# A change to a kernel

A Trainium2 kernel in Tile for eight cores. Each change is traced through the code before it is run; then its result is given, and at the end why.

## The reference

~~~python
import numpy as np
import jax
import jax.numpy as jnp
def _softmax(x, axis=-1):
    return jax.nn.softmax(x, axis=axis)
def _gelu(x):
    return jax.nn.gelu(x, approximate=True)
def _silu(x):
    return jax.nn.silu(x)
def _sigmoid(x):
    return jax.nn.sigmoid(x)
def _layernorm(x, axis=-1, eps=1e-5):
    m = jnp.mean(x, axis=axis, keepdims=True)
    v = jnp.var(x, axis=axis, keepdims=True)
    return (x - m) / jnp.sqrt(v + eps)
def _scatter_add(tgt, idx, src, axis=0):
    return tgt.at[idx].add(src)
def _segment_sum(src, seg, n):
    return jax.ops.segment_sum(src, seg, n)
kernel_name = 'mk_metaformer_d1_conv_nchw256_f18715'
def setup_float32(seed: int = 0):
    np.random.seed(seed)
    _w = jnp.asarray
    def _rec_inputs():
        import jax
        import jax.numpy as jnp
        _gk = jax.random.key(0)
        x = -0.000929 + 1 * jax.random.normal(jax.random.fold_in(_gk, 1), (1, 256, 64, 64), jnp.float32)
        return x
    x = _rec_inputs()
    def _L0_conv_setup():
        import jax, jax.numpy as jnp
        import numpy as np
        N_FEAT = 256
        NUM_HEADS = 8
        EPS = 1e-12
        def _l2norm(t):
            n = jnp.linalg.norm(t, axis=-1, keepdims=True)
            return t / jnp.maximum(n, EPS)
        key = jax.random.key(0)
        k1, k2, k3 = jax.random.split(key, 3)
        b, c, h, w = (1, N_FEAT, 64, 64)
        x = jax.random.normal(k1, (b, c, h, w), dtype=jnp.float32)
        w_qkv = jax.random.normal(k2, (3 * c, c), dtype=jnp.float32) * (1.0 / np.sqrt(c))
        w_proj = jax.random.normal(k3, (c, c), dtype=jnp.float32) * (1.0 / np.sqrt(c))
        temperature = jnp.ones((NUM_HEADS, 1, 1), dtype=jnp.float32)
        return {'x': x, 'w_qkv': w_qkv, 'w_proj': w_proj, 'temperature': temperature}
    _L0_conv_all = _L0_conv_setup()
    _L0_conv_in = {k: v for k, v in _L0_conv_all.items() if k in ('w_qkv', 'w_proj', 'temperature', )}
    del _L0_conv_all
    def _L0_ffn_setup():
        import jax, jax.numpy as jnp
        import numpy as np
        N_EXPERTS = 8
        TOP_K = 2
        key = jax.random.key(0)
        ks = jax.random.split(key, 5)
        B, T, C, E, H = (8, 2048, 256, 8, 682)
        scale = 1.0 / np.sqrt(C)
        return {'x': jax.random.normal(ks[0], (B, T, C), dtype=jnp.float32), 'router_w': jax.random.normal(ks[1], (E, C), dtype=jnp.float32) * scale, 'w1': jax.random.normal(ks[2], (E, H, C), dtype=jnp.float32) * scale, 'w2': jax.random.normal(ks[3], (E, C, H), dtype=jnp.float32) * (1.0 / np.sqrt(H)), 'w3': jax.random.normal(ks[4], (E, H, C), dtype=jnp.float32) * scale}
    _L0_ffn_all = _L0_ffn_setup()
    _L0_ffn_in = {k: v for k, v in _L0_ffn_all.items() if k in ('router_w', 'w1', 'w2', 'w3', )}
    del _L0_ffn_all
    return {
        "x": x,
        "L0_conv_w_qkv": _L0_conv_in["w_qkv"],
        "L0_conv_w_proj": _L0_conv_in["w_proj"],
        "L0_conv_temperature": _L0_conv_in["temperature"],
        "L0_ffn_router_w": _L0_ffn_in["router_w"],
        "L0_ffn_w1": _L0_ffn_in["w1"],
        "L0_ffn_w2": _L0_ffn_in["w2"],
        "L0_ffn_w3": _L0_ffn_in["w3"],
    }
def reference_float32(x, L0_conv_w_qkv, L0_conv_w_proj, L0_conv_temperature, L0_ffn_router_w, L0_ffn_w1, L0_ffn_w2, L0_ffn_w3):
    import jax
    import jax.numpy as jnp
    def _L0_conv_ref(x, w_qkv, w_proj, temperature):
        import jax, jax.numpy as jnp
        import numpy as np
        N_FEAT = 256
        NUM_HEADS = 8
        EPS = 1e-12
        def _l2norm(t):
            n = jnp.linalg.norm(t, axis=-1, keepdims=True)
            return t / jnp.maximum(n, EPS)
        b, c, h, w = x.shape
        heads = temperature.shape[0]
        d = c // heads
        hw = h * w
        xf = x.reshape(b, c, hw)
        qkv = jnp.einsum('oc,bcs->bos', w_qkv, xf)
        qkv = qkv.reshape(b, 3, heads, d, hw)
        q, k, v = (qkv[:, 0], qkv[:, 1], qkv[:, 2])
        q = jnp.swapaxes(q, -2, -1)
        k = jnp.swapaxes(k, -2, -1)
        v = jnp.swapaxes(v, -2, -1)
        q = _l2norm(q)
        k = _l2norm(k)
        attn = jnp.einsum('bhsd,bhtd->bhst', q, k) * temperature[None]
        attn = jax.nn.softmax(attn, axis=-1)
        out = jnp.einsum('bhst,bhtd->bhsd', attn, v)
        out = out.transpose(0, 2, 1, 3).reshape(b, c, h, w)
        out = jnp.einsum('oc,bchw->bohw', w_proj, out)
        return out
    def _L0_ffn_ref(x, router_w, w1, w2, w3):
        import jax, jax.numpy as jnp
        import numpy as np
        N_EXPERTS = 8
        TOP_K = 2
        B, T, C = x.shape
        flat = x.reshape(-1, C)
        logits = flat @ router_w.T
        probs = jax.nn.softmax(logits, axis=-1)
        topk_probs, topk_idx = jax.lax.top_k(probs, TOP_K)
        topk_probs = topk_probs / (jnp.sum(topk_probs, axis=-1, keepdims=True) + 1e-09)
        onehot = jax.nn.one_hot(topk_idx, N_EXPERTS, dtype=flat.dtype)
        gates = jnp.einsum('nk,nke->ne', topk_probs, onehot)
        h1 = jnp.einsum('nc,ehc->neh', flat, w1)
        h3 = jnp.einsum('nc,ehc->neh', flat, w3)
        h = jax.nn.silu(h1) * h3
        y = jnp.einsum('neh,ech->nec', h, w2)
        out = jnp.einsum('ne,nec->nc', gates, y)
        return out.reshape(B, T, C)
    def _gn(v, G=32, eps=1e-5):
        B_, C_, H_, W_ = v.shape
        g = v.reshape(B_, G, C_ // G, H_, W_)
        m = jnp.mean(g, axis=(2, 3, 4), keepdims=True)
        s = jnp.var(g, axis=(2, 3, 4), keepdims=True)
        return ((g - m) / jnp.sqrt(s + eps)).reshape(v.shape)
    def _ln_c(v, eps=1e-6):
        m = jnp.mean(v, axis=1, keepdims=True)
        s = jnp.var(v, axis=1, keepdims=True)
        return (v - m) / jnp.sqrt(s + eps)
    def _ln_t(v, eps=1e-5):
        m = jnp.mean(v, axis=-1, keepdims=True)
        s = jnp.var(v, axis=-1, keepdims=True)
        return (v - m) / jnp.sqrt(s + eps)
    def _to_tokens(v):
        B_, C_, H_, W_ = v.shape
        return v.reshape(B_, C_, H_ * W_).transpose(0, 2, 1)
    def _from_tokens(t, like):
        B_, C_, H_, W_ = like.shape
        return t.transpose(0, 2, 1).reshape(B_, C_, H_, W_)
    x = x + _L0_conv_ref(_ln_c(x), L0_conv_w_qkv, L0_conv_w_proj, L0_conv_temperature)
    t = _to_tokens(x)
    t = t + _L0_ffn_ref(_ln_t(t), L0_ffn_router_w, L0_ffn_w1, L0_ffn_w2, L0_ffn_w3)
    x = _from_tokens(t, x)
    return x
_drawn_inputs = setup_float32
def setup_float32(seed=0):
    import zlib
    import numpy as np
    out = dict(_drawn_inputs(seed))
    spreads = {'L0_conv_temperature': (1.0, 0.2)}
    factors = {}
    for name, (base, spread) in spreads.items():
        noise = np.random.default_rng([zlib.crc32(name.encode()), seed]).standard_normal(out[name].shape)
        drawn = base * np.exp(spread * noise) if base else spread * noise
        out[name] = jnp.asarray(drawn.astype(out[name].dtype))
    for name, factor in factors.items():
        out[name] = (out[name] * factor).astype(out[name].dtype)
    return out
def setup_inputs():
    return {k: jnp.asarray(v).astype(jnp.bfloat16) for k, v in setup_float32(0).items()}
def reference(**inputs):
    out = reference_float32(**{k: v.astype(jnp.float32) for k, v in inputs.items()})
    return jax.tree.map(lambda v: v.astype(jnp.bfloat16), out)
~~~

## The kernel

This version passes the check below. Parts that the changes do not touch are left out, as marked.

~~~python
import numpy as np
import concourse.bass as bass
import concourse.tile as tile
from concourse import mybir
from concourse.masks import make_identity
F32 = mybir.dt.float32
I32 = mybir.dt.int32
BF = mybir.dt.bfloat16
ALU = mybir.AluOpType
ACT = mybir.ActivationFunctionType
AX = mybir.AxisListType
ONE2 = float(np.frombuffer(np.uint32(0x3F803F80).tobytes(), np.float32)[0])
P = 128
C = 256
S = 4096
NT = S // P
D = 32
E = 8
H = 682
HP = 768
HT = HP // P
WF = 4 * HP + HT * C
TSAFE = 30.0
CAP = 64
GROUPS = [list(range(8))]
GT = 8
def input_shard_spec():
    return {}
def kernel(tc, ins, outs):
# ... lines 30 to 52 left out
    ):
        qx = big.tile([P, S], BF, name="qx")
        kx = big.tile([P, S], BF, name="kx")
        qkv = big.tile([P, NT, 161], BF, name="qkv")
        wmine = big.tile([P, WF], BF, name="wmine")
        xown = big.tile([P, 2, 16, D], BF, name="xown")
        wex = big.tile([P, E, WF], BF, name="wex")
        wq_nat = const.tile([96, C], BF, name="wq_nat")
        t_sb = const.tile([P, 1], BF, name="t_sb")
        tf = const.tile([P, 1], F32, name="tf")
        wp_nat = const.tile([P, 2, C], BF, name="wp_nat")
        tall = const.tile([1, E], BF, name="tall")
        flag = const.tile([1, 1], I32, name="flag")
        ovf = const.tile([1, 8], F32, name="ovf")
        ovr = const.tile([1, E, 8], F32, name="ovr")
        tri = const.tile([P, P], BF, name="tri")
        iota = const.tile([P, CAP], F32, name="iota")
        r_nat = const.tile([E, C], BF, name="r_nat")
        ident = const.tile([P, P], BF, name="ident")
        ident32 = const.tile([P, P], F32, name="ident32")
        wall = const.tile([P, 2, 97], BF, name="wall")
        onesc = const.tile([P, 1], BF, name="onesc")
        warm = const.tile([P, 512], BF, name="warm")
        dum = const.tile([P, 1], F32, name="dum")
        wpT = const.tile([P, 2, C], BF, name="wpT")
        rT = const.tile([P, 2, E], F32, name="rT")
        with tc.sbuf_pool(name="xp", bufs=1) as xp:
            x_sb = xp.tile([P, 2, S], BF, name="x_sb")
            xsq = xp.tile([P, 2, S], BF, name="xsq")
            w2n = xp.tile([P, 2, HP], BF, name="w2n")
            w3n = xp.tile([P, HT, C], BF, name="w3n")
            w1n = xp.tile([P, HT, C], BF, name="w1n")
# ... lines 85 to 93 left out
            HM = 5 * P
# ... lines 95 to 113 left out
            tabs = small.tile([1, 2], F32, name="tabs")
# ... lines 115 to 122 left out
            wps = ps_m.tile([P, 512], F32, name="m")
            for i in range(16):
                nc.tensor.matmul(wps[:], lhsT=warm[:, 0:P], rhs=warm[:], start=True, stop=True)
            wsum = small.tile([96, 1], F32, name="wsum")
            nc.vector.reduce_sum(wsum[:], wq_nat[:], axis=AX.X)
            wmean = small.tile([96, 1], F32, name="wmean")
            nc.vector.tensor_scalar(out=wmean[:], in0=wsum[:], scalar1=1.0 / C, scalar2=None, op0=ALU.mult)
            wcen = small.tile([96, C], BF, name="wcen")
            nc.vector.tensor_scalar(out=wcen[:], in0=wq_nat[:], scalar1=wmean[:], scalar2=None, op0=ALU.subtract)
            wtp = ps_av.tile([P, 2, 96], BF, name="wtp", tag="av")
# ... lines 133 to 140 left out
            def order_after(inst, before):
                tc.add_manual_dep(inst.ins, before.ins.name, mybir.DependencyInfo(mybir.DependencyClass.NoSync, mybir.DependencyReason.SCHED_ONLY), reason="engine order")
            xr = x_sb[:].rearrange("p k (h c j) -> p k j h c", j=16, h=2)
            xqr = xsq[:].rearrange("p k (h c j) -> p k j h c", j=16, h=2)
            def rsqrt(y, v, n, shape):
                sh = small.tile([P] + shape, I32, name="sh")
                nc.vector.tensor_scalar(out=sh[0:n], in0=v.bitcast(I32), scalar1=1, scalar2=None, op0=ALU.logical_shift_right)
                nc.vector.tensor_scalar(out=y.bitcast(I32), in0=sh[0:n], scalar1=-1.0, scalar2=1597463007.0, op0=ALU.mult, op1=ALU.add)
                yy = small.tile([P] + shape, F32, name="yy")
                for _ in range(2):
                    nc.vector.tensor_tensor(out=yy[0:n], in0=y, in1=y, op=ALU.mult)
                    nc.vector.scalar_tensor_tensor(out=yy[0:n], in0=yy[0:n], scalar=-0.5, in1=v, op0=ALU.mult, op1=ALU.mult)
                    nc.vector.scalar_tensor_tensor(out=y, in0=yy[0:n], scalar=1.5, in1=y, op0=ALU.add, op1=ALU.mult)
            def qkv_group(g, after=None):
                gp = [ps_h.tile([P, 4, P], F32, name="h")[:] for _ in range(2)]
                sqt = work.tile([P, GT, 2, 32], F32, name="sqt")
                n2 = small.tile([P, GT, 2], F32, name="n2")
                sm = small.tile([P, GT, 2], F32, name="sm")
# ... lines 159 to 171 left out
                m2 = small.tile([P, GT], F32, name="m2")
                nc.vector.tensor_tensor(out=m2[:], in0=sm[:, :, 0], in1=sm[:, :, 0], op=ALU.mult)
                var = small.tile([P, GT], F32, name="var")
                nc.vector.tensor_tensor(out=var[:], in0=sm[:, :, 1], in1=m2[:], op=ALU.subtract)
                nf = small.tile([P, GT, 3], F32, name="nf")
                nc.vector.tensor_scalar(out=nf[:, :, 2], in0=var[:], scalar1=0.0, scalar2=1e-6, op0=ALU.max, op1=ALU.add)
                nc.vector.scalar_tensor_tensor(out=nf[:, :, 0:2], in0=nf[:, :, 2:3].broadcast_to([P, GT, 2]), scalar=1e-24, in1=n2[:], op0=ALU.mult, op1=ALU.max)
                f = small.tile([P, GT, 3], F32, name="f")
                if g == 0:
                    rf = small.tile([P, GT, 3], F32, name="rf")
# ... lines 182 to 195 left out
                tk = (ps_av.tile([P, GT * P], BF, name="tk", tag="av") if g == 0 else ps_m.tile([P, GT * P], BF, name="m"))
                if g == 0:
                    tq = ps_m.tile([P, GT * P], BF, name="m")
# ... lines 199 to 210 left out
            def q_rows(g):
                c0 = g * GT * P
                tq = ps_m.tile([P, GT * P], BF, name="m")
                for i in range(GT):
                    nc.tensor.transpose(tq[:, i * P:(i + 1) * P], qkv[:, g * GT + i, 0:P], ident[:])
                nc.vector.tensor_scalar(out=qx[:, c0:c0 + GT * P], in0=tq[:], scalar1=tf[:], scalar2=None, op0=ALU.mult)
            def attention(j0, nr, hooks={}, split=(0, 0), guard=False):
                sc = nr * 256
                tb = max(1, 1024 // sc)
                qk_mm = []
                av = ps_av.tile([P, 2 * nr, 33], F32, name="av")
                def scores(t):
                    if t in hooks:
                        hooks[t](qk_mm)
                    sp = ps_s.tile([P, tb, sc], F32, name="sp")
                    for b in range(tb):
                        for h0 in range(0, sc, 512):
                            w = min(512, sc - h0)
                            o = j0 * 256 + h0
                            if guard:
                                r, pos = slice(0, 64), (0, 0)
                            elif split[0] <= t < split[1]:
                                p0 = 64 * (h0 // 512 % 2)
                                r, pos = slice(p0, p0 + 64), (p0, 0)
                            else:
                                r, pos = slice(0, P), (0, 0)
                            mm = nc.tensor.matmul(sp[:, b, h0:h0 + w], lhsT=kx[r, (t + b) * P:(t + b + 1) * P], rhs=qx[r, o:o + w], start=True, stop=True, tile_position=pos)
                        qk_mm.append(mm)
                    return sp
                ahead = [scores(0), scores(tb)]
                for t in range(0, NT, tb):
                    sp = ahead.pop(0)
                    pt = ptp.tile([P, tb, sc], BF, name="pt")
                    nc.scalar.activation(pt[:], sp[:], ACT.Exp, scale=1.0 if guard or split[0] <= t < split[1] else 0.5)
                    if t + 2 * tb < NT:
                        ahead.append(scores(t + 2 * tb))
                    for b in range(tb):
                        for s in range(2 * nr):
                            nc.tensor.matmul(av[:, s, :], lhsT=pt[:, b, s * P:(s + 1) * P], rhs=qkv[:, t + b, 128:161],
                                             start=(t + b == 0 and s == 0), stop=(t + b == NT - 1), skip_group_check=True)
                rc = small.tile([P, 2 * nr], F32, name="rc")
                nc.vector.reciprocal(rc[:], av[:, :, 32])
                a_sb = work.tile([P, 2, nr, D], BF, name="a_sb")
                for half in range(2):
                    nc.vector.tensor_tensor(
                        out=a_sb[:, half, :, :], in0=av[:].rearrange("p (j h) d -> p j h d", h=2)[:, :, half, 0:32],
                        in1=rc[:].rearrange("p (j h) -> p j h", h=2)[:, :, half].unsqueeze(2).broadcast_to([P, nr, 32]), op=ALU.mult)
                return a_sb
            def weights_prep():
                for k in range(2):
                    tp = ps_m.tile([P, 2, P], BF, name="m")
# ... lines 262 to 264 left out
                rn32 = small.tile([E, C], F32, name="rn32")
                nc.vector.tensor_copy(rn32[:], r_nat[:])
                rsum = small.tile([E, 1], F32, name="rsum")
                nc.vector.reduce_sum(rsum[:], rn32[:], axis=AX.X)
                nc.vector.tensor_scalar(out=rsum[:], in0=rsum[:], scalar1=1.0 / C, scalar2=None, op0=ALU.mult)
                nc.vector.tensor_scalar(out=rn32[:], in0=rn32[:], scalar1=rsum[:], scalar2=None, op0=ALU.subtract)
                tpr = ps_m.tile([P, 2, E], F32, name="m")
                for k in range(2):
                    nc.tensor.transpose(tpr[:, k, :], rn32[:, k * P:(k + 1) * P], ident32[0:E, 0:E])
                nc.vector.tensor_copy(rT[:], tpr[:])
                for wi, wn in enumerate((w1n, w3n)):
                    tp = ps_s.tile([P, 2 * HP], BF, name="sp")
                    for k in range(2):
                        for t in range(HT):
                            nc.tensor.transpose(tp[:, k * HP + t * P:k * HP + (t + 1) * P], wn[:, t, k * P:(k + 1) * P], ident[:])
                    o = wi * 2 * HP
                    if wi == 0:
                        nc.scalar.activation(wmine[:, o:o + 2 * HP], tp[:], ACT.Copy)
                    else:
                        nc.vector.tensor_copy(wmine[:, o:o + 2 * HP], tp[:])
                tp = ps_s.tile([P, 2 * HP], BF, name="sp")
                for t in range(HT):
                    for k in range(2):
                        nc.tensor.transpose(tp[:, t * C + k * P:t * C + (k + 1) * P], w2n[:, k, t * P:(t + 1) * P], ident[:])
                nc.vector.tensor_copy(wmine[:, 4 * HP:], tp[:])
                with tc.collective(replica_groups=GROUPS, shared_outs=[wex[:]], sems=1) as cc:
                    (sem,) = cc.sems
                    inc = cc.remote_dma_broadcast_einops(wex[:], wmine[:], remote_sem=sem, repeat="R p f -> S p R f")
                    cc.wait_inc(sem, inc, acquire=[wex[:]])
            qkv_group(0)
            weights_prep()
            prev = attention(0, 4, {1: lambda q: qkv_group(1, q[0]), 8: lambda q: qkv_group(2, q[4]), 16: lambda q: qkv_group(3, q[12])}, (0, NT))
            for g in range(1, NT // GT):
                q_rows(g)
        with tc.sbuf_pool(name="late", bufs=2) as late:
            def norm_route(pm, tag, lhs_a, lhs_x, n, x1name, dense=True):
                def pt_(shape, dt=F32):
                    return pm.tile(shape, dt, name="m", tag=tag)
                x1 = pt_([P, C])
                for k in range(2):
                    nc.tensor.matmul(x1[0:n, k * P:(k + 1) * P], lhsT=lhs_x(k), rhs=ident[:], start=(k == 0), stop=False, skip_group_check=True)
                for half in range(2):
                    nc.tensor.matmul(x1[0:n, :], lhsT=lhs_a(half), rhs=wpT[:, half, :], start=False, stop=(half == 1), skip_group_check=True)
                acc = late.tile([P, C], F32, name=x1name, bufs=4 if x1name == "acc4" else 1)
                nc.vector.tensor_copy(acc[0:n], x1[0:n, :])
                bs = small.tile([P, 6], F32, name="bs")
                nc.vector.bn_stats(bs[0:n], x1[0:n, :])
                tps = pt_([P, 2, P])
                for k in range(2):
                    nc.tensor.transpose(tps[:, k, 0:n], acc[0:n, k * P:(k + 1) * P], ident32[0:n, 0:n])
                tc32 = late.tile([P, 2, P], F32, name="tc32", bufs=1)
                nc.vector.tensor_copy(tc32[:, :, 0:n], tps[:, :, 0:n])
                mv = small.tile([P, 2], F32, name="mv")
                nc.vector.bn_aggr(mv[0:n], bs[0:n])
                ve = small.tile([P, 1], F32, name="ve")
                nc.vector.tensor_scalar(out=ve[0:n], in0=mv[0:n, 1:2], scalar1=1e-5, scalar2=None, op0=ALU.add)
                lg = pt_([P, E])
                for k in range(2):
                    nc.tensor.matmul(lg[0:n], lhsT=tc32[:, k, 0:n], rhs=rT[:, k, :], start=(k == 0), stop=(k == 1))
                l = small.tile([P, E], F32, name="l")
                nc.vector.tensor_copy(l[0:n], lg[0:n])
                mx = small.tile([P, 8], F32, name="mx")
                nc.vector.max(mx[0:n], l[0:n])
                if not dense:
                    mk = small.tile([P, E], BF, name="mk")
                    nc.vector.tensor_scalar(out=mk[0:n], in0=l[0:n], scalar1=mx[0:n, 1:2], scalar2=None, op0=ALU.is_ge)
                rs = small.tile([P, 1], F32, name="rs")
                rsqrt(rs[0:n], ve[0:n], n, [1])
                ls = small.tile([P, E], F32, name="ls")
                nc.vector.tensor_scalar(out=ls[0:n], in0=l[0:n], scalar1=mx[0:n, 0:1], scalar2=rs[0:n], op0=ALU.subtract, op1=ALU.mult)
                ex = small.tile([P, E], F32, name="ex")
                zz = small.tile([P, 1], F32, name="zz")
                nc.scalar.activation(ex[0:n], ls[0:n], ACT.Exp, accum_out=zz[0:n])
                if dense:
                    tt = late.tile([P, C], F32, name="tt", bufs=1)
                    nc.vector.tensor_scalar(out=tt[0:n], in0=acc[0:n], scalar1=mv[0:n, 0:1], scalar2=rs[0:n], op0=ALU.subtract, op1=ALU.mult)
                    tpb = pt_([P, 2, P])
                    for k in range(2):
                        nc.tensor.transpose(tpb[:, k, 0:n], tt[0:n, k * P:(k + 1) * P], ident32[0:n, 0:n])
                    tcb = late.tile([P, 2, P], BF, name="tcb")
                    nc.vector.tensor_copy(tcb[:, :, 0:n], tpb[:, :, 0:n])
                else:
                    tcb = late.tile([P, C], BF, name="ttb", bufs=4)
                    nc.vector.tensor_scalar(out=tcb[0:n], in0=acc[0:n], scalar1=mv[0:n, 0:1], scalar2=rs[0:n], op0=ALU.subtract, op1=ALU.mult)
                em = small.tile([P, E], F32, name="em")
                s2 = small.tile([P, 1], F32, name="s2")
                nc.vector.scalar_tensor_tensor(out=em[0:n], in0=l[0:n], scalar=mx[0:n, 1:2], in1=ex[0:n], op0=ALU.is_ge, op1=ALU.mult, accum_out=s2[0:n])
                den = small.tile([P, 1], F32, name="den")
                nc.vector.scalar_tensor_tensor(out=den[0:n], in0=zz[0:n], scalar=1e-9, in1=s2[0:n], op0=ALU.mult, op1=ALU.add)
                rd = small.tile([P, 1], F32, name="rd")
                nc.vector.reciprocal(rd[0:n], den[0:n])
                gt = small.tile([P, E], F32, name="gt")
                nc.vector.tensor_scalar(out=gt[0:n], in0=em[0:n], scalar1=rd[0:n], scalar2=None, op0=ALU.mult)
                if dense:
                    return acc, tcb, gt
                gb = small.tile([P, E], BF, name="gb", bufs=4)
                nc.vector.tensor_copy(gb[0:n], gt[0:n])
                return acc, tcb, gb, mk
            def route(c, a_sb):
                tok = slice(4 * c, 4 * c + 4)
                acc, ttb, gb, mk = norm_route(
                    ps_m, "m", lambda half: a_sb[:, half, :, :].rearrange("p j d -> p (j d)"),
                    lambda k: xown[:, k, tok, :].rearrange("p j d -> p (j d)"), P, "acc4", dense=False)
                ps = ps_m.tile([P, 2, E], F32, name="m")
                nc.tensor.matmul(ps[:, 0, :], lhsT=tri[:], rhs=mk[:], start=True, stop=True)
                nc.tensor.matmul(ps[0:1, 1, :], lhsT=onesc[:], rhs=mk[:], start=True, stop=True)
                pm = small.tile([P, E], F32, name="pm")
                nc.vector.scalar_tensor_tensor(out=pm[:], in0=ps[:, 0, :], scalar=1.0, in1=mk[:], op0=ALU.add, op1=ALU.mult)
                dm = late.tile([P, E, CAP], BF, name="dm")
                nc.vector.tensor_tensor(out=dm[:], in0=iota[:].unsqueeze(1).broadcast_to([P, E, CAP]), in1=pm[:].unsqueeze(2).broadcast_to([P, E, CAP]), op=ALU.is_equal)
                cm = small.tile([1, 1], F32, name="cm")
                nc.vector.tensor_reduce(out=cm[:], in_=ps[0:1, 1, :], axis=AX.X, op=ALU.max)
                nc.vector.tensor_scalar(out=ovf[:, c + 1:c + 2], in0=cm[:], scalar1=float(CAP), scalar2=None, op0=ALU.is_gt)
                return dict(c=c, acc=acc, ttb=ttb, gb=gb, dm=dm)
            def dispatch(st):
                dm, gb = st["dm"], st["gb"]
                pair = [dm[:, 2 * g:2 * g + 2, :].rearrange("p e c -> p (e c)") for g in range(E // 2)]
                xg = late.tile([P, 2, 2, 2, P], BF, name="xg", bufs=2)
                for g2 in range(2):
                    xp_ = ps_h.tile([P, 2, 2, P], F32, name="h")
                    for g in range(2):
                        for k in range(2):
                            nc.tensor.matmul(xp_[:, g, k, :], lhsT=st["ttb"][:, k * P:(k + 1) * P], rhs=pair[2 * g2 + g], start=True, stop=True)
                    nc.vector.tensor_copy(xg[:, g2], xp_[:])
                tp = ps_m.tile([P, E // 2, P], BF, name="m")
                for g in range(E // 2):
                    nc.tensor.transpose(tp[:, g, :], pair[g], ident[:])
                dt = late.tile([P, E // 2, P], BF, name="dt")
                nc.vector.tensor_copy(dt[:], tp[:])
                gp = ps_m.tile([P, E // 2, 2], F32, name="m")
                for g in range(E // 2):
                    nc.tensor.matmul(gp[:, g, :], lhsT=pair[g], rhs=gb[:, 2 * g:2 * g + 2], start=True, stop=True)
                gs = small.tile([P, E // 2], F32, name="gsl")
                for i in range(2):
                    pl = slice(i * CAP, (i + 1) * CAP)
                    nc.vector.tensor_scalar(out=gs[pl], in0=gp[pl, :, i], scalar1=0.5, scalar2=None, op0=ALU.mult)
                ysb = late.tile([P, E // 2, C], BF, name="ysb", bufs=1)
                st.update(xg=xg, dt=dt, gs=gs, ysb=ysb)
            def experts(st, wide, junk=None):
                gs, ysb, xg = st["gs"], st["ysb"], st["xg"]
                for g in range(E // 2):
                    hTs = []
                    for i in range(2):
                        e = 2 * g + i
                        hT = late.tile([P, HT, CAP], BF, name="hT", bufs=4)
                        hTs.append(hT)
                        for t0, nt, pool in ([(0, HT, ps_s)] if wide and i else [(0, 3, ps_h), (3, 3, ps_h)]):
                            if pool is ps_s:
                                hf = ps_s.tile([P, 2, 512], F32, name="sp")
                                hh = hf[:, :, 0:nt * CAP].rearrange("p a (i c) -> p a i c", i=nt)
                            else:
                                hh = ps_h.tile([P, 2, nt, CAP], F32, name="h")[:]
                            for a in range(2):
                                for t in range(nt):
                                    for k in range(2):
                                        o = (2 * a + k) * HP + (t0 + t) * P
                                        nc.tensor.matmul(hh[:, a, t, :], lhsT=wex[:, e, o:o + P], rhs=xg[:, g // 2, g % 2, k, i * CAP:(i + 1) * CAP], start=(k == 0), stop=(k == 1))
                            if wide:
                                for _ in range(nt // 3):
                                    nc.tensor.matmul(junk[:], lhsT=warm[:, 0:P], rhs=warm[:], start=True, stop=True)
                            th = late.tile([P, HT, CAP], F32, name="th")
                            nc.scalar.activation(th[:, 0:nt], hh[:, 0], ACT.Tanh, scale=0.5)
                            u = late.tile([P, HT, CAP], F32, name="u")
                            nc.vector.scalar_tensor_tensor(out=u[:, 0:nt], in0=th[:, 0:nt], scalar=1.0, in1=hh[:, 0], op0=ALU.add, op1=ALU.mult)
                            nc.vector.tensor_tensor(out=hT[:, t0:t0 + nt], in0=u[:, 0:nt], in1=hh[:, 1], op=ALU.mult)
                    y = ps_m.tile([P, C], F32, name="m")
                    for t in range(HT):
                        for i in range(2):
                            o = 4 * HP + t * C
                            nc.tensor.matmul(y[i * CAP:(i + 1) * CAP, :], lhsT=hTs[i][:, t, :], rhs=wex[:, 2 * g + i, o:o + C], start=(t == 0), stop=(t == HT - 1), tile_position=(0, i * CAP))
                    nc.vector.tensor_scalar(out=ysb[:, g, :], in0=y[:], scalar1=gs[:, g:g + 1], scalar2=None, op0=ALU.mult)
            def combine(st, last):
                o = ps_h.tile([P, 2, P], F32, name="h")
                for k in range(2):
                    cs = slice(k * P, (k + 1) * P)
                    nc.tensor.matmul(o[:, k, :], lhsT=st["acc"][:, cs], rhs=ident32[:], start=True, stop=False)
                    for g in range(E // 2):
                        nc.tensor.matmul(o[:, k, :], lhsT=st["ysb"][:, g, cs], rhs=st["dt"][:, g, :], start=False, stop=(g == E // 2 - 1))
                emit(4 * st["c"], 4, o, last)
            def emit(j0, nr, o, last=False):
                tok = slice(j0, j0 + nr)
                n = nr * D
                osb = late.tile([P, 2 * n], BF, name="osb")
                nc.vector.tensor_copy(osb[:], o[:].rearrange("p k t -> p (k t)"))
                recv = late.tile([P, E, 2 * n], BF, name="recv")
                with tc.collective(replica_groups=GROUPS, shared_outs=[recv[:]], sems=1) as cc:
                    (sem,) = cc.sems
                    inc = cc.remote_dma_broadcast_einops(recv[:], osb[:], remote_sem=sem, repeat="R p f -> S p R f")
                    cc.wait_inc(sem, inc, acquire=[recv[:]])
                fin = late.tile([P, 2, nr, E, D], BF, name="fin", bufs=1)
                rv = recv[:].rearrange("p r (k j d) -> p k j r d", k=2, j=nr)
                if last:
                    nc.vector.tensor_copy(fin[:, 0], rv[:, 0])
                    nc.sync.dma_start(out=ov[:, 0, tok, :], in_=fin[:, 0].rearrange("p j r d -> p j (r d)"))
                    nc.scalar.activation(fin[:, 1], rv[:, 1], ACT.Copy)
                    nc.scalar.dma_start(out=ov[:, 1, tok, :], in_=fin[:, 1].rearrange("p j r d -> p j (r d)"))
                else:
                    for k in range(2):
                        nc.gpsimd.tensor_copy(fin[:, k], rv[:, k])
                    nc.sync.dma_start(out=ov[:, :, tok, :], in_=fin[:].rearrange("p k j r d -> p k j (r d)"))
            def ffn(j0, nr, a_sb):
                tok = slice(j0, j0 + nr)
                n = nr * D
                acc, tcb, gt = norm_route(
                    ps_m, "m", lambda half: a_sb[:, half, :, :].rearrange("p j d -> p (j d)"),
                    lambda k: xown[:, k, tok, :].rearrange("p j d -> p (j d)"), n, "acc")
                ti = 2 if n > 64 else 3
                for e in range(E):
                    y = ps_m.tile([P, C], F32, name="m")
                    for t0 in range(0, HT, ti):
                        hh = ps_h.tile([P, 2, ti, n], F32, name="h")
                        for a in range(2):
                            for i in range(ti):
                                for k in range(2):
                                    o = (2 * a + k) * HP + (t0 + i) * P
                                    nc.tensor.matmul(hh[:, a, i, :], lhsT=wex[:, e, o:o + P], rhs=tcb[:, k, 0:n], start=(k == 0), stop=(k == 1))
                        th = late.tile([P, ti, n], F32, name="th")
                        nc.scalar.activation(th[:], hh[:, 0, :, :], ACT.Tanh, scale=0.5)
                        u = late.tile([P, ti, n], F32, name="u")
                        nc.vector.scalar_tensor_tensor(out=u[:], in0=th[:], scalar=1.0, in1=hh[:, 0, :, :], op0=ALU.add, op1=ALU.mult)
                        hT = late.tile([P, ti, n], BF, name="hT", bufs=4)
                        nc.vector.scalar_tensor_tensor(out=hT[:], in0=u[:], scalar=0.5, in1=hh[:, 1, :, :], op0=ALU.mult, op1=ALU.mult)
                        for i in range(ti):
                            o = 4 * HP + (t0 + i) * C
                            nc.tensor.matmul(y[0:n, :], lhsT=hT[:, i, :], rhs=wex[:, e, o:o + C], start=(t0 + i == 0), stop=(t0 + i == HT - 1))
                    nc.vector.scalar_tensor_tensor(out=acc[0:n], in0=y[0:n, :], scalar=gt[0:n, e:e + 1], in1=acc[0:n], op0=ALU.mult, op1=ALU.add)
                fo = ps_m.tile([P, 2, n], F32, name="m")
                for k in range(2):
                    nc.tensor.transpose(fo[:, k, :], acc[0:n, k * P:(k + 1) * P], ident32[0:n, 0:n])
                emit(j0, nr, fo)
            for c in range(4):
                st = route(c, prev)
                dispatch(st)
                if c < 3:
                    experts(st, False)
                    combine(st, False)
                    prev = attention(4 * c + 4, 4)
                else:
                    junk = ps_av.tile([P, 512], F32, name="junk", tag="av")
                    experts(st, True, junk)
# ... lines 505 to 508 left out
                    fsum = small.tile([1, 1], F32, name="fsum")
                    nc.vector.tensor_reduce(out=fsum[:], in_=ovr[:].rearrange("p r f -> p (r f)"), axis=AX.X, op=ALU.max)
                    nc.vector.tensor_copy(flag[:], fsum[:])
                    combine(st, True)
            unsafe = nc.values_load(flag[:, 0:1], min_val=0, max_val=1)
            with tc.If(unsafe > 0):
                mxs = const.tile([P, NT, 4], F32, name="mxs")
                for t in range(NT):
                    for b in range(4):
                        sp = ps_s.tile([P, 1024], F32, name="sp")
                        for h in range(2):
                            nc.tensor.matmul(sp[:, h * 512:(h + 1) * 512], lhsT=qx[0:64, t * P:(t + 1) * P], rhs=kx[0:64, b * 1024 + h * 512:b * 1024 + (h + 1) * 512], start=True, stop=True)
                        nc.vector.tensor_reduce(out=mxs[:, t, b:b + 1], in_=sp[:], axis=AX.X, op=ALU.max)
                mrow = const.tile([P, NT], F32, name="mrow")
                nc.vector.tensor_reduce(out=mrow[:], in_=mxs[:], axis=AX.X, op=ALU.max)
                mneg = const.tile([P, NT], BF, name="mneg")
                nc.vector.tensor_scalar(out=mneg[:], in0=mrow[:], scalar1=-1.0, scalar2=None, op0=ALU.mult)
                mt = ps_m.tile([P, P], BF, name="m")
                nc.tensor.transpose(mt[0:NT, :], mneg[:], ident[:])
                ms = const.tile([NT, P], BF, name="ms")
                nc.vector.tensor_copy(ms[:], mt[0:NT, :])
                nc.gpsimd.memset(kx[32:33, :].bitcast(F32), ONE2)
                for t in range(NT):
                    nc.sync.dma_start(out=qx[32:33, t * P:(t + 1) * P], in_=ms[t:t + 1, :])
                for j0 in range(0, 16, 4):
                    ffn(j0, 4, attention(j0, 4, guard=True))
~~~

## The check

Each version is built for the chip and then run in the instruction-level simulator with its race detector on. The run must end, and the outputs must be finite and agree with the reference within bounds. A version can fail by a data race, a semaphore race, a deadlock, NaN or inf, wrong values, a read of memory that it has not written, or a refusal by the build. The simulator fills memory that was never written with NaN and refuses most reads of bytes that still belong to an earlier tile. Tile gives a tile its slot at its first write; tiles of one tag take their slots in the order in which the code first writes them, while other ready work may be reordered; a deadlock over slots is found when the kernel is built.

## Change 1, to the kernel above

~~~diff
--- before.py
+++ after.py
@@ -297,21 +297,32 @@
             for g in range(1, NT // GT):
                 q_rows(g)
         with tc.sbuf_pool(name="late", bufs=2) as late:
-            def norm_route(pm, tag, lhs_a, lhs_x, n, x1name, dense=True):
+            def norm_route(pm, tag, lhs_a, lhs_x, n, x1name, dense=True, last=False):
                 def pt_(shape, dt=F32):
                     return pm.tile(shape, dt, name="m", tag=tag)
                 x1 = pt_([P, C])
                 for k in range(2):
-                    nc.tensor.matmul(x1[0:n, k * P:(k + 1) * P], lhsT=lhs_x(k), rhs=ident[:], start=(k == 0), stop=False, skip_group_check=True)
+                    mmx = nc.tensor.matmul(x1[0:n, k * P:(k + 1) * P], lhsT=lhs_x(k), rhs=ident[:], start=(k == 0), stop=False, skip_group_check=True)
                 for half in range(2):
-                    nc.tensor.matmul(x1[0:n, :], lhsT=lhs_a(half), rhs=wpT[:, half, :], start=False, stop=(half == 1), skip_group_check=True)
+                    mma = nc.tensor.matmul(x1[0:n, :], lhsT=lhs_a(half), rhs=wpT[:, half, :], start=False, stop=(half == 1), skip_group_check=True)
                 acc = late.tile([P, C], F32, name=x1name, bufs=4 if x1name == "acc4" else 1)
-                nc.vector.tensor_copy(acc[0:n], x1[0:n, :])
+                if last:
+                    jk = ps_s.tile([P, 512], F32, name="jk", tag="sp")
+                    def fill(cnt, before):
+                        for _ in range(cnt):
+                            order_after(nc.tensor.matmul(jk[:], lhsT=warm[:, 0:P], rhs=warm[:], start=True, stop=True), before)
+                    fill(3, mmx)
+                    fill(2, mma)
+                    nc.scalar.activation(acc[0:n], x1[0:n, :], ACT.Copy)
+                else:
+                    nc.vector.tensor_copy(acc[0:n], x1[0:n, :])
                 bs = small.tile([P, 6], F32, name="bs")
                 nc.vector.bn_stats(bs[0:n], x1[0:n, :])
                 tps = pt_([P, 2, P])
                 for k in range(2):
-                    nc.tensor.transpose(tps[:, k, 0:n], acc[0:n, k * P:(k + 1) * P], ident32[0:n, 0:n])
+                    mmt = nc.tensor.transpose(tps[:, k, 0:n], acc[0:n, k * P:(k + 1) * P], ident32[0:n, 0:n])
+                if last:
+                    fill(2, mmt)
                 tc32 = late.tile([P, 2, P], F32, name="tc32", bufs=1)
                 nc.vector.tensor_copy(tc32[:, :, 0:n], tps[:, :, 0:n])
                 mv = small.tile([P, 2], F32, name="mv")
@@ -320,7 +331,9 @@
                 nc.vector.tensor_scalar(out=ve[0:n], in0=mv[0:n, 1:2], scalar1=1e-5, scalar2=None, op0=ALU.add)
                 lg = pt_([P, E])
                 for k in range(2):
-                    nc.tensor.matmul(lg[0:n], lhsT=tc32[:, k, 0:n], rhs=rT[:, k, :], start=(k == 0), stop=(k == 1))
+                    mml = nc.tensor.matmul(lg[0:n], lhsT=tc32[:, k, 0:n], rhs=rT[:, k, :], start=(k == 0), stop=(k == 1))
+                if last:
+                    fill(3, mml)
                 l = small.tile([P, E], F32, name="l")
                 nc.vector.tensor_copy(l[0:n], lg[0:n])
                 mx = small.tile([P, 8], F32, name="mx")
@@ -360,11 +373,11 @@
                 gb = small.tile([P, E], BF, name="gb", bufs=4)
                 nc.vector.tensor_copy(gb[0:n], gt[0:n])
                 return acc, tcb, gb, mk
-            def route(c, a_sb):
+            def route(c, a_sb, last):
                 tok = slice(4 * c, 4 * c + 4)
                 acc, ttb, gb, mk = norm_route(
                     ps_m, "m", lambda half: a_sb[:, half, :, :].rearrange("p j d -> p (j d)"),
-                    lambda k: xown[:, k, tok, :].rearrange("p j d -> p (j d)"), P, "acc4", dense=False)
+                    lambda k: xown[:, k, tok, :].rearrange("p j d -> p (j d)"), P, "acc4", dense=False, last=last)
                 ps = ps_m.tile([P, 2, E], F32, name="m")
                 nc.tensor.matmul(ps[:, 0, :], lhsT=tri[:], rhs=mk[:], start=True, stop=True)
                 nc.tensor.matmul(ps[0:1, 1, :], lhsT=onesc[:], rhs=mk[:], start=True, stop=True)
@@ -376,7 +389,7 @@
                 nc.vector.tensor_reduce(out=cm[:], in_=ps[0:1, 1, :], axis=AX.X, op=ALU.max)
                 nc.vector.tensor_scalar(out=ovf[:, c + 1:c + 2], in0=cm[:], scalar1=float(CAP), scalar2=None, op0=ALU.is_gt)
                 return dict(c=c, acc=acc, ttb=ttb, gb=gb, dm=dm)
-            def dispatch(st):
+            def dispatch(st, last=False):
                 dm, gb = st["dm"], st["gb"]
                 pair = [dm[:, 2 * g:2 * g + 2, :].rearrange("p e c -> p (e c)") for g in range(E // 2)]
                 xg = late.tile([P, 2, 2, 2, P], BF, name="xg", bufs=2)
@@ -385,7 +398,10 @@
                     for g in range(2):
                         for k in range(2):
                             nc.tensor.matmul(xp_[:, g, k, :], lhsT=st["ttb"][:, k * P:(k + 1) * P], rhs=pair[2 * g2 + g], start=True, stop=True)
-                    nc.vector.tensor_copy(xg[:, g2], xp_[:])
+                    if last and g2:
+                        nc.scalar.activation(xg[:, g2], xp_[:], ACT.Copy)
+                    else:
+                        nc.vector.tensor_copy(xg[:, g2], xp_[:])
                 tp = ps_m.tile([P, E // 2, P], BF, name="m")
                 for g in range(E // 2):
                     nc.tensor.transpose(tp[:, g, :], pair[g], ident[:])
@@ -397,10 +413,16 @@
                 gs = small.tile([P, E // 2], F32, name="gsl")
                 for i in range(2):
                     pl = slice(i * CAP, (i + 1) * CAP)
-                    nc.vector.tensor_scalar(out=gs[pl], in0=gp[pl, :, i], scalar1=0.5, scalar2=None, op0=ALU.mult)
+                    nc.vector.tensor_scalar(out=gs[pl], in0=gp[pl, :, i], scalar1=1.0 if last else 0.5, scalar2=None, op0=ALU.mult)
                 ysb = late.tile([P, E // 2, C], BF, name="ysb", bufs=1)
                 st.update(xg=xg, dt=dt, gs=gs, ysb=ysb)
-            def experts(st, wide, junk=None):
+            def residual(st, o):
+                for k in range(2):
+                    nc.tensor.matmul(o[:, k * P:(k + 1) * P], lhsT=st["acc"][:, k * P:(k + 1) * P], rhs=ident32[:], start=(k == 0), stop=False, skip_group_check=True)
+            def gather(st, o, g):
+                for k in range(2):
+                    nc.tensor.matmul(o[:, k * P:(k + 1) * P], lhsT=st["ysb"][:, g, k * P:(k + 1) * P], rhs=st["dt"][:, g, :], start=False, stop=(g == E // 2 - 1), skip_group_check=True)
+            def experts(st, wide, avb=None):
                 gs, ysb, xg = st["gs"], st["ysb"], st["xg"]
                 for g in range(E // 2):
                     hTs = []
@@ -418,34 +440,48 @@
                                 for t in range(nt):
                                     for k in range(2):
                                         o = (2 * a + k) * HP + (t0 + t) * P
-                                        nc.tensor.matmul(hh[:, a, t, :], lhsT=wex[:, e, o:o + P], rhs=xg[:, g // 2, g % 2, k, i * CAP:(i + 1) * CAP], start=(k == 0), stop=(k == 1))
+                                        mm = nc.tensor.matmul(hh[:, a, t, :], lhsT=wex[:, e, o:o + P], rhs=xg[:, g // 2, g % 2, k, i * CAP:(i + 1) * CAP], start=(k == 0), stop=(k == 1))
                             if wide:
                                 for _ in range(nt // 3):
-                                    nc.tensor.matmul(junk[:], lhsT=warm[:, 0:P], rhs=warm[:], start=True, stop=True)
+                                    order_after(nc.tensor.matmul(avb[:, 256:512], lhsT=warm[:, 0:P], rhs=warm[:, 0:256], start=False, stop=False, skip_group_check=True), mm)
                             th = late.tile([P, HT, CAP], F32, name="th")
-                            nc.scalar.activation(th[:, 0:nt], hh[:, 0], ACT.Tanh, scale=0.5)
-                            u = late.tile([P, HT, CAP], F32, name="u")
-                            nc.vector.scalar_tensor_tensor(out=u[:, 0:nt], in0=th[:, 0:nt], scalar=1.0, in1=hh[:, 0], op0=ALU.add, op1=ALU.mult)
+                            if wide:
+                                nc.scalar.activation(th[:, 0:nt], hh[:, 0], ACT.Silu)
+                                u = th
+                            else:
+                                nc.scalar.activation(th[:, 0:nt], hh[:, 0], ACT.Tanh, scale=0.5)
+                                u = late.tile([P, HT, CAP], F32, name="u")
+                                nc.vector.scalar_tensor_tensor(out=u[:, 0:nt], in0=th[:, 0:nt], scalar=1.0, in1=hh[:, 0], op0=ALU.add, op1=ALU.mult)
                             nc.vector.tensor_tensor(out=hT[:, t0:t0 + nt], in0=u[:, 0:nt], in1=hh[:, 1], op=ALU.mult)
                     y = ps_m.tile([P, C], F32, name="m")
-                    for t in range(HT):
-                        for i in range(2):
+                    for t in reversed(range(HT)):
+                        for i in (1, 0):
                             o = 4 * HP + t * C
-                            nc.tensor.matmul(y[i * CAP:(i + 1) * CAP, :], lhsT=hTs[i][:, t, :], rhs=wex[:, 2 * g + i, o:o + C], start=(t == 0), stop=(t == HT - 1), tile_position=(0, i * CAP))
-                    nc.vector.tensor_scalar(out=ysb[:, g, :], in0=y[:], scalar1=gs[:, g:g + 1], scalar2=None, op0=ALU.mult)
-            def combine(st, last):
-                o = ps_h.tile([P, 2, P], F32, name="h")
-                for k in range(2):
-                    cs = slice(k * P, (k + 1) * P)
-                    nc.tensor.matmul(o[:, k, :], lhsT=st["acc"][:, cs], rhs=ident32[:], start=True, stop=False)
-                    for g in range(E // 2):
-                        nc.tensor.matmul(o[:, k, :], lhsT=st["ysb"][:, g, cs], rhs=st["dt"][:, g, :], start=False, stop=(g == E // 2 - 1))
-                emit(4 * st["c"], 4, o, last)
+                            nc.tensor.matmul(y[i * CAP:(i + 1) * CAP, :], lhsT=hTs[i][:, t, :], rhs=wex[:, 2 * g + i, o:o + C], start=(t == HT - 1), stop=(t == 0), tile_position=(0, i * CAP))
+                    if not wide:
+                        nc.vector.tensor_scalar(out=ysb[:, g, :], in0=y[:], scalar1=gs[:, g:g + 1], scalar2=None, op0=ALU.mult)
+                    else:
+                        nc.vector.tensor_scalar(out=ysb[:, g, 0:P], in0=y[:, 0:P], scalar1=gs[:, g:g + 1], scalar2=None, op0=ALU.mult)
+                        nc.scalar.activation(ysb[:, g, P:C], y[:, P:C], ACT.Copy, scale=gs[:, g:g + 1])
+                        if g > 0:
+                            gather(st, avb, g - 1)
+                if wide:
+                    gather(st, avb, E // 2 - 1)
+            def combine(st):
+                o = ps_h.tile([P, 2 * P], F32, name="h")
+                residual(st, o)
+                for g in range(E // 2):
+                    gather(st, o, g)
+                emit(4 * st["c"], 4, o[:].rearrange("p (k t) -> p k t", k=2))
             def emit(j0, nr, o, last=False):
                 tok = slice(j0, j0 + nr)
                 n = nr * D
                 osb = late.tile([P, 2 * n], BF, name="osb")
-                nc.vector.tensor_copy(osb[:], o[:].rearrange("p k t -> p (k t)"))
+                if last:
+                    nc.vector.tensor_copy(osb[:, 0:n], o[:, 0, :])
+                    nc.scalar.activation(osb[:, n:2 * n], o[:, 1, :], ACT.Copy)
+                else:
+                    nc.vector.tensor_copy(osb[:], o.rearrange("p k t -> p (k t)"))
                 recv = late.tile([P, E, 2 * n], BF, name="recv")
                 with tc.collective(replica_groups=GROUPS, shared_outs=[recv[:]], sems=1) as cc:
                     (sem,) = cc.sems
@@ -456,7 +492,8 @@
                 if last:
                     nc.vector.tensor_copy(fin[:, 0], rv[:, 0])
                     nc.sync.dma_start(out=ov[:, 0, tok, :], in_=fin[:, 0].rearrange("p j r d -> p j (r d)"))
-                    nc.scalar.activation(fin[:, 1], rv[:, 1], ACT.Copy)
+                    nc.vector.tensor_copy(fin[:, 1, 0:nr // 2], rv[:, 1, 0:nr // 2])
+                    nc.scalar.activation(fin[:, 1, nr // 2:], rv[:, 1, nr // 2:], ACT.Copy)
                     nc.scalar.dma_start(out=ov[:, 1, tok, :], in_=fin[:, 1].rearrange("p j r d -> p j (r d)"))
                 else:
                     for k in range(2):
@@ -491,17 +528,18 @@
                 fo = ps_m.tile([P, 2, n], F32, name="m")
                 for k in range(2):
                     nc.tensor.transpose(fo[:, k, :], acc[0:n, k * P:(k + 1) * P], ident32[0:n, 0:n])
-                emit(j0, nr, fo)
+                emit(j0, nr, fo[:])
             for c in range(4):
-                st = route(c, prev)
-                dispatch(st)
+                st = route(c, prev, c == 3)
+                dispatch(st, c == 3)
                 if c < 3:
                     experts(st, False)
-                    combine(st, False)
+                    combine(st)
                     prev = attention(4 * c + 4, 4)
                 else:
-                    junk = ps_av.tile([P, 512], F32, name="junk", tag="av")
-                    experts(st, True, junk)
+                    avb = ps_av.tile([P, 512], F32, name="avb", tag="av")
+                    residual(st, avb)
+                    experts(st, True, avb)
                     with tc.collective(replica_groups=GROUPS, shared_outs=[ovr[:]], sems=1) as cc:
                         (sem,) = cc.sems
                         inc = cc.remote_dma_broadcast_einops(ovr[:], ovf[:], remote_sem=sem, repeat="R p f -> S p R f")
@@ -509,7 +547,7 @@
                     fsum = small.tile([1, 1], F32, name="fsum")
                     nc.vector.tensor_reduce(out=fsum[:], in_=ovr[:].rearrange("p r f -> p (r f)"), axis=AX.X, op=ALU.max)
                     nc.vector.tensor_copy(flag[:], fsum[:])
-                    combine(st, True)
+                    emit(12, 4, avb[:, 0:256].rearrange("p (k t) -> p k t", k=2), True)
             unsafe = nc.values_load(flag[:, 0:1], min_val=0, max_val=1)
             with tc.If(unsafe > 0):
                 mxs = const.tile([P, NT, 4], F32, name="mxs")
~~~

### Trace

1. The hunks, in order.
 - `norm_route`: new `last` flag; names `mmx`, `mma`, `mmt`, `mml`; new PSUM tile `jk` (tag "sp"); ten fill matmuls ordered by `order_after`; `acc` copied by ScalarE instead of VectorE when last.
 - `route`, `dispatch`: pass `last`; the second `xg` half goes through ScalarE; the `gs` factor is 1.0 instead of 0.5.
 - `residual`, `gather`: new helpers that split the old `combine` matmuls.
 - `experts`: fillers go to `avb[:, 256:512]` with `start=False`; Silu replaces Tanh when wide; `y` loops are reversed; `ysb` is written by two engines; gathers are interleaved.
 - `combine`, `emit`, `ffn`: `o` becomes an AP; the last `osb` and `fin` copies are split over VectorE and ScalarE.
 - Main loop: `junk` becomes `avb` (tag "av"); `residual` comes before `experts`; `emit(12, 4, ...)` is direct.

2. Does `jk` fit its tag and find a slot? An attention `sp` tile is `[P, 1, 1024]` F32, 4096 bytes or two banks. `jk` is 2048 bytes, one bank, and each matmul writes 512 fp32, exactly that bank. Its first write is `fill(3, mmx)`. `mmx` needs only `xown`, `ident` and a "m" slot, so it may be ready before `attention(12, 4)` ends. Tag order then makes the fill wait for the attention's `sp` tiles, whose releases need only their Exp reads. Those Exps need no result of the fills or of `x1`, and that attention has no hooks, so it takes no "m" tile. The wait therefore ends. The next "sp" tile is `hf` in the wide `experts`, first written after `fill(3, mml)`. That fill needs `lg`, which depends on `tc32`, `acc` and `x1`, none of which needs `hf`. No cycle appears.

3. Are the fills legal? `order_after` is a function of the enclosing kernel and was defined before `norm_route` runs. Each call passes an instruction already created, so the edge runs from a later matmul to an earlier one on the same engine. Within one call of `norm_route` with `last` true, `fill` and `jk` are defined before the uses after `mmt` and `mml`. `warm` is `[P, 512]` BF and already feeds the earlier `wps` matmuls. `jk` is never read.

4. The ScalarE copy of `x1`: `nc.scalar.activation(acc[0:n], x1[0:n, :], ACT.Copy)` reads PSUM and writes fp32 SBUF, both legal. `bn_stats` on VectorE reads the same bank, and the Trainium skill's PSUM page makes even read against read a collision. Tile serializes any same-bank pair of two engines within one tensor, so `x1` has an order. The same rule covers the two readers of `y` and the two readers of `avb` in the last `emit`. The `xg` ScalarE read has one reader for its `xp_` tile.

5. The written bits of `avb`. `residual(st, avb)` with k=0 uses `start=True`: it clears the bits of the 2 KiB bank on all four quadrants and writes columns 0–127. With k=1, `start=False` finds clear bits at columns 128–255 and overwrites. The PSUM page states this overwrite rule. The first filler into columns 256–511 likewise overwrites, and later ones add.
 Count per g: i=0 has two chunks of nt=3, one filler each; i=1 has one chunk of nt=6, two fillers. That is 4 per pair and 16 in all, finite sums of the `warm` product. No filler has `start=True`, so none clears the bits of the live columns.

6. Could k=1 or a filler run before the clearing k=0? If k=1 came first, its bits would be erased and the first gather would overwrite the residual. k=0 and k=1 have the same inputs (`acc`, `ident32`) and the same tile, and k=0 is traced first. Tile treats two TensorE accesses in one bank as ordered by the queue, and PSUM writes land in issue order. A filler additionally waits for `mm`, which needs `xg`, hence routing work that follows `acc`. A filler out of place would touch only columns that are never read. The order holds.

7. Accumulation through the gathers. At g=1 the code calls `gather(st, avb, 0)`, at g=2 it gathers 1, at g=3 it gathers 2, and after the loop it gathers 3. All four pairs appear once. Each reads `ysb[:, g, k*P:(k+1)*P]` and `dt[:, g, :]`. The halves 0:P and P:C of `ysb` are written by VectorE and ScalarE before their gather in code order, so the read after write is tracked. `stop` is true only for g=3, on the columns that `emit` reads. Columns 256–511 never stop, but nothing reads them, and every matmul there carries `skip_group_check=True`.

8. The plain `combine`. `o` is `[P, 256]` fp32 in one bank; the same clear at k=0 covers both halves. The old form set `start=True` for k=1 after k=0 had finished its sums; the new one interleaves both k, so a second start would have cleared live bits, but `start=(k == 0)` avoids it. `emit` now receives an AP from `rearrange("p (k t) -> p k t", k=2)`, and `ffn` passes `fo[:]`, so both `o.rearrange` and `o[:, 0, :]` act on APs.

9. Scale factors. Old: (tanh(x/2)+1)·x·h3 times 0.5 in `gs`, equal to silu(x)·h3. New last chunk: Silu(x)·h3 with `gs` factor 1.0. `dispatch(st, c == 3)` and `wide` are both true exactly at c=3, so the factors match. For c=0..2 the Tanh form keeps 0.5. `ffn` keeps its own 0.5. `u = th` is F32 `[P, HT, CAP]`, sliced 0:nt as before; the wide i=1 trip has nt=6 and fills all six.

10. Is Silu legal? The Trainium skill's ScalarE page lists Silu among the functions and says that the back end places the table load. `ACT.Copy` with `scale=gs[:, g:g + 1]` uses a per-partition SBUF operand, which the ACTIVATE form allows; the output is bf16 in SBUF. The Copy id has special operand handling whose detail the Trainium skill does not give, so a small doubt stays there.

11. Reversed `y` loops. First trip t=5, i=1 writes partitions 64–127 with `start=True`; then i=0 writes 0–63 with `start=True`. The zero regions are different quadrants, so neither clears the other. The last trip, t=0, stops both. `tile_position=(0, 64)` agrees with the output's partition 64. `hTs[1][:, 5, :]` was written by the last chunk, nt=6. Both `hT` tiles are complete without any result of `y`, so four slots suffice.

12. The av tag. `avb` takes 2048 bytes, as `junk` did. Its first write needs `acc`, which follows the last read of the attention's `av` through `a_sb`. The slot is therefore released by work that precedes `residual`. It is freed after `emit`'s two reads, before the guarded branch writes new "av" tiles.

13. The last `emit`. `osb[:, 0:128]` and `osb[:, 128:256]` together cover the tile before the broadcast. `fin[:, 1, 0:2]` by VectorE and `fin[:, 1, 2:]` by ScalarE cover j=0..3; the ScalarE DMA reads all of `fin[:, 1]` and depends on both writers. The collective order is unchanged: `ovr` first, then `recv`.

14. Weighing. No fault follows from the printed lines. The riskiest new access is the shared `avb` bank, where fillers and sums coexist; `start=(k == 0)` in `residual` together with `start=False` elsewhere closes it. The remaining doubt is the handling of Silu and of Copy with a pointer scale. The forecast is a pass.

Verdict before the run: it passes the check (chance of passing: 84 in 100).

### Result

The version passed the check.

## Why change 1 passed

A near version gave wrong values:

~~~text
AssertionError: relative error 4.789229e-01 > 2e-2
assert 0.47892286607588785 < 0.02
~~~

From that version to this one:

~~~diff
--- before.py
+++ after.py
@@ -444,5 +444,5 @@
                             if wide:
                                 for _ in range(nt // 3):
-                                    order_after(nc.tensor.matmul(avb[:, 256:512], lhsT=warm[:, 0:P], rhs=warm[:, 0:256], start=True, stop=True, skip_group_check=True), mm)
+                                    order_after(nc.tensor.matmul(avb[:, 256:512], lhsT=warm[:, 0:P], rhs=warm[:, 0:256], start=False, stop=False, skip_group_check=True), mm)
                             th = late.tile([P, HT, CAP], F32, name="th")
                             if wide:
~~~

The tightest place is the bank of `avb`. Columns 0–255 hold the residual and the expert sums from `residual(st, avb)` until `emit(12, 4, ...)`, while 16 warm-up matmuls write columns 256–511: in code order eight before gather 0, four before gather 1 and four before gather 2. The Trainium skill's PSUM page gives the rule: a matmul with the start flag clears the written bits of the whole 2 KiB bank in every quadrant it writes, and a later matmul without it overwrites where the bit is clear. The version keeps one start, `start=(k == 0)` in `residual`; fillers and gathers use `start=False`, so the bits of columns 0–255 stay set and each gather adds.

The near version differs only in the filler's flags, `start=True, stop=True`. Each filler writes all 128 partitions, so it clears the bits of all four quadrants, and the next gather replaces the running sum. In code order gather 0 overwrites the residual, gather 1 overwrites gather 0 and gather 2 overwrites gather 1; only gathers 2 and 3 remain for the last chunk's tokens. Its run ended finite with `relative error 4.789229e-01`; the message names no matmul, but those flags are the only difference. The old `junk` tile carried `start=True` safely because it held no live sums.

The trace in hindsight. The forecast was right. Step 5 decided it, with steps 6 and 7: one clearing start, 16 fillers without it, and four gathers that add. Step 11's nt=6 holds only for the wide pass: for c=0..2 `hTs[1][:, 5, :]` comes from the chunk with t0=3 and nt=3, which also precedes `y` in the code. The recount agrees: 3+2+2+3 fills in `norm_route`, and 4 fillers for each of 4 pairs. The pass settles step 10's doubt about Silu and about Copy with a pointer scale, as far as the simulator goes; on a chip this is not run. Step 6 took it that TensorE writes to one tile keep their code order; the page says queue order, and the pass agrees. Step 5's word that the filler sums are finite rests on left-out lines, since the fill of `warm` is not printed; nothing reads those sums.

To carry over. When filler matmuls move into a PSUM bank that holds an open accumulation, check that none of them carries the start flag: disjoint columns do not protect the sum, since the flag clears the whole bank in the quadrants written.
